# A change to a kernel

A Trainium2 kernel in Tile. Each change is traced through the code before it is run; then its result is given, and at the end why.

## The inputs

From the reference program:

~~~python
kernel_name = 'mk_gnn_resnorm_d4_gnn_r8_b444d9'
~~~

The reference program's inputs, by name, type and shape:

~~~text
x: float32 [12500, 128]
src: int32 [200000]
dst: int32 [200000]
edge_attr_32: float32 [200000, 32]
edge_attr_32_n2: float32 [200000, 32]
edge_attr_50: float32 [200000, 50]
edge_type_16: int32 [200000]
edge_weight: float32 [200000]
L0_gnn_fw1: float32 [50, 128]
L0_gnn_fb1: float32 [128]
L0_gnn_fw2: float32 [128, 128]
L0_gnn_fb2: float32 [128]
L0_gnn_aw1: float32 [128, 128]
L0_gnn_ab1: float32 [128]
L0_gnn_aw2: float32 [128, 128]
L0_gnn_ab2: float32 [128]
L0_gnn_ow1: float32 [128, 128]
L0_gnn_ob1: float32 [128]
L0_gnn_ow2: float32 [128, 128]
L0_gnn_ob2: float32 [128]
L2_gnn_W1: float32 [128, 128]
L2_gnn_b1: float32 [128]
L2_gnn_W2: float32 [128, 128]
L2_gnn_b2: float32 [128]
L3_gnn_weight: float32 [8, 128, 128]
L3_gnn_comp: float32 [16, 8]
L3_gnn_attn_w1: float32 [320, 128]
L3_gnn_attn_b1: float32 [128]
L3_gnn_attn_w2: float32 [128, 1]
L3_gnn_attn_b2: float32 [1]
L3_gnn_update: float32 [128, 128]
~~~

## The kernel

This version passes the check below. Parts that the changes do not touch are left out, as marked.

~~~python
from contextlib import ExitStack
import concourse.bass as bass
import concourse.tile as tile
from concourse import mybir
from concourse.masks import make_identity
from concourse._compat import with_exitstack
F32 = mybir.dt.float32
BF16 = mybir.dt.bfloat16
I32 = mybir.dt.int32
AF = mybir.ActivationFunctionType
OP = mybir.AluOpType
AX = mybir.AxisListType
PSUM = bass.MemoryType.PSUM
DRAM = bass.MemoryType.DRAM
P = 128
N = 12500
D = 128
E = 200000
NB = 98
NP = NB * P
NW = NP + P
GE = 512
J = GE // P
NG = -(-E // GE)
EP = NG * GE
T = NG * J
# ... lines 27 to 34 left out
HW = 5
# ... lines 36 to 40 left out
class Consts:
    def __init__(self, nc, pool):
        self.ident = pool.tile([P, P], F32, name="ident")
        make_identity(nc, self.ident)
        self.row = pool.tile([P, P], F32, name="row")
        nc.gpsimd.iota(self.row, pattern=[[1, P]], base=0, channel_multiplier=0,
                       allow_small_or_imprecise_dtypes=True)
        self.nodes = pool.tile([P, NB + 1], F32, name="nodes")
        nc.gpsimd.iota(self.nodes, pattern=[[P, NB + 1]], base=0, channel_multiplier=1,
                       allow_small_or_imprecise_dtypes=True)
        self.ones = pool.tile([P, P], F32, name="ones")
# ... lines 52 to 56 left out
        self.before = pool.tile([P, P], BF16, name="before")
# ... lines 58 to 68 left out
def load_const(nc, pool, ap, shape, name, queue=None):
# ... lines 70 to 91 left out
    for _ in range(HBATCHES):
# ... lines 93 to 104 left out
HK = HBATCHES * HS // P
class Edges:
    def __init__(self, tc, c, i, pool):
        self.nc, self.c, self.i = tc.nc, c, i
        self.at = pool.tile([P, T], I32, name="at")
        self.drel = pool.tile([P, T], F32, name="drel")
# ... lines 111 to 118 left out
    def load_more(self, pool, queue):
        self.w = pool.tile([P, T], F32, name="wgt")
        queue.dma_start(self.w, self.i["w_c"])
        self.rel = pool.tile([P, T], I32, name="rel")
        queue.dma_start(self.rel, self.i["rel_c"])
    def steps(self, wk, ps):
# ... lines 125 to 129 left out
        src = wk.tile([P, T], I32, name="src_in")
# ... lines 131 to 180 left out
        nc.vector.tensor_tensor(self.drel.rearrange("p (g j) -> p g j", j=J),
                                dst.rearrange("p (g j) -> p g j", j=J),
                                pb[:, :, None].to_broadcast([P, NG, J]), op=OP.subtract)
        yield
        most, least, good = one("most"), one("least"), one("good")
        nc.vector.tensor_reduce(most, self.drel, axis=AX.X, op=OP.max)
        yield
        whole, rest = E // P, E % P
        nc.vector.tensor_reduce(least, self.drel[:, :whole], axis=AX.X, op=OP.min)
        nc.vector.tensor_tensor(least[:rest], least[:rest], self.drel[:rest, whole:whole + 1], op=OP.min)
        yield
        nc.vector.tensor_scalar(good, most, float(P - 1), None, op0=OP.is_le)
        nc.vector.scalar_tensor_tensor(good, least, 0.0, good, op0=OP.is_ge, op1=OP.mult)
        nc.vector.tensor_tensor(over.rearrange("p (g j) -> p g j", j=J),
                                self.drel.rearrange("p (g j) -> p g j", j=J),
                                px[:, :, None].to_broadcast([P, NG, J]), op=OP.subtract)
# ... lines 197 to 199 left out
        nc.vector.scalar_tensor_tensor(good, most2, 0.0, good, op0=OP.is_le, op1=OP.mult)
# ... lines 201 to 205 left out
        nc.vector.scalar_tensor_tensor(good, most3, HW - 0.5, good, op0=OP.is_le, op1=OP.mult)
        nc.vector.scalar_tensor_tensor(good, least3, 0.0, good, op0=OP.is_ge, op1=OP.mult)
        pg = by_group("pb")
        nc.tensor.matmul(pg[0:1, 0:1], good, c.ones[:, 0:1], start=True, stop=True)
        yield
        hi = wk.tile([P, T], I32, name="node_hi")
        nc.vector.tensor_scalar(hi, src, 7, None, op0=OP.logical_shift_right)
        nc.vector.scalar_tensor_tensor(self.dense_key, hi[:, :HC], float(HW), self.dense_at, op0=OP.mult, op1=OP.add)
        yield
        nc.vector.tensor_scalar(src, src, P - 1, None, op0=OP.bitwise_and)
        nc.vector.tensor_copy(self.dense_lo, src[:, :HC])
        yield
        nc.vector.scalar_tensor_tensor(self.at, src, float(NB), hi, op0=OP.mult, op1=OP.add)
        yield
        nc.vector.scalar_tensor_tensor(fits_f, pg[0:1, 0:1], P - 0.5, far, op0=OP.is_ge, op1=OP.mult)
        nc.vector.tensor_mul(late, late, late)
        nc.vector.scalar_tensor_tensor(late, late, N * (GE / E) ** 2, base, op0=OP.mult, op1=OP.is_ge)
# ... lines 223 to 225 left out
        nc.vector.scalar_tensor_tensor(few, base[:, gs:gs + 1], P * HALF - 0.5, few, op0=OP.is_ge, op1=OP.mult)
        nc.vector.tensor_tensor(self.fits, few, fits_f, op=OP.mult)
def cols(g):
    return slice(g * J, (g + 1) * J)
# ... lines 230 to 236 left out
def one_hot(nc, c, pool, at, dtype, width=P, name="oh"):
    oh = pool.tile([P, J, width], dtype, name=name)
    nc.vector.tensor_tensor(oh, c.row[:, None, :width].to_broadcast([P, J, width]),
                            at[:, :, None].to_broadcast([P, J, width]), op=OP.is_equal)
    return oh
def one_hots(nc, c, oh, at):
    for j in range(J):
        nc.vector.tensor_scalar(oh[:, j, :], c.row, at[:, j:j + 1], None, op0=OP.is_equal)
    return oh
def one_hot_weighted(nc, c, oh, at, weight):
    for j in range(J):
        nc.vector.tensor_scalar(oh[:, j, :], c.row, at[:, j:j + 1], weight[:, j:j + 1],
                                op0=OP.is_equal, op1=OP.mult)
    return oh
class Sums:
    def __init__(self, nc, pool, tag):
        self.nc, self.pool, self.tag, self.bank, self.n = nc, pool, tag, None, 0
    def of(self, x, oh):
        if self.n % 4 == 0:
            self.bank = self.pool.tile([P, 4, P], F32, name="pa", tag=self.tag)
        pa = self.bank[:, self.n % 4, :]
        self.n += 1
        for j in range(J):
            self.nc.tensor.matmul(pa, x[:, j, :], oh[:, j, :], start=j == 0, stop=j == J - 1)
        return pa
class Bases:
    def __init__(self, engine, row, name, most=NP - 1):
        self.engine, self.row, self.name, self.most, self.of, self.n = engine, row, name, most, {}, 0
    def __getitem__(self, g):
        if g not in self.of:
            a = g - g % RL
            n = min(RL, self.row.shape[1] - a)
            self.n += 1
            regs = [self.engine.alloc_register(f"{self.name}{self.n}_{k}") for k in range(n)]
            self.engine.load(regs, self.row[0:1, a:a + n], bass_reorder=False)
# ... lines 272 to 274 left out
def add_window(nc, acc, pa, bases, g, width=P):
    to = acc[:, bass.ds(bases[g], width)]
    nc.vector.tensor_add(to, to, pa)
def twins(nc, c, pool, row, col, at, past, dtype):
    eq = pool.tile([P, J, P], dtype, name="eq")
    nc.vector.tensor_tensor(eq, row.rearrange("p (j e) -> p j e", j=J),
                            col[:, :, None].to_broadcast([P, J, P]), op=OP.is_equal)
    ahead = pool.tile([P, J, P], BF16, name="ahead")
    nc.vector.tensor_tensor(ahead, eq, c.before[:, None, :].to_broadcast([P, J, P]), op=OP.mult)
    n = pool.tile([P, J], F32, name="n_ahead")
    nc.vector.tensor_reduce(n, ahead, axis=AX.X, op=OP.add)
    off = pool.tile([P, J], F32, name="off")
    nc.vector.scalar_tensor_tensor(off, n, 0.0, past, op0=OP.is_gt, op1=OP.mult)
    to = pool.tile([P, J], I32, name="to")
    nc.vector.tensor_tensor(to, off, at, op=OP.add)
    return eq, to
def scatter_add(nc, accs, to, msg, first):
    for j in range(J):
        nc.gpsimd.indirect_dma_start(
            out=accs[(first + j) % len(accs)],
            out_offset=bass.IndirectOffsetOnAxis(ap=to[:, j:j + 1], axis=0),
            in_=msg[:, j, :], in_offset=None, compute_op=OP.add)
def fill_zero(zero, acc, queue, part=None):
    flat = acc.rearrange("(p r) d -> p (r d)", p=P)
    step = NW // ZF
    for k in range(ZF) if part is None else (part,):
        queue.dma_start(flat[:, k * step:(k + 1) * step], zero)
# ... lines 302 to 305 left out
class Norm:
    def __init__(self, tc, c, x, pool, name):
        self.nc, self.c, self.x, self.pool, self.name = tc.nc, c, x, pool, name
    def blocks(self, b0, n, apply_on_act=False):
# ... lines 310 to 316 left out
        nc.scalar.activation(rs, mv[:, :, 1], AF.Sqrt, bias=self.c.eps)
        nc.vector.reciprocal(rs, rs)
        if apply_on_act:
            off = self.pool.tile([P, n], F32, name=f"{self.name}_off", bufs=3)
            nc.vector.scalar_tensor_tensor(off, mv[:, :, 0], -1.0, rs, op0=OP.mult, op1=OP.mult)
        for b in range(n):
            xb = self.x[:, b0 + b, :]
            if apply_on_act:
                nc.scalar.activation(xb, xb, AF.Identity, bias=off[:, b:b + 1], scale=rs[:, b:b + 1])
                continue
            nc.vector.tensor_scalar(xb, xb, mv[:, b, 0:1], rs[:, b:b + 1], op0=OP.subtract, op1=OP.mult)
# ... lines 328 to 330 left out
def kernel_body(ctx: ExitStack, tc: tile.TileContext, i, out):
    nc = tc.nc
    consts = ctx.enter_context(tc.tile_pool(name="consts", bufs=1))
    dram = ctx.enter_context(tc.tile_pool(name="dram", bufs=1, space=DRAM))
    c = Consts(nc, consts)
    ed = Edges(tc, c, i, consts)
# ... lines 337 to 343 left out
    counts, weights = (dram.tile([HBATCHES * P, NB * HS], F32, name=f"dense_{n}") for n in ("counts", "weights"))
    general = [[dram.tile([NW, D], F32, name=f"general{n}_{k}") for k in range(K)] for n in range(3)]
    w = Weights()
    for n, shape in (("aw1", [D, D]), ("aw2", [D, D])):
        setattr(w, n, load_const(nc, consts, i[f"L0_gnn_{n}"], shape, n, nc.scalar))
    w.ab1 = load_const(nc, consts, column(i["L0_gnn_ab1"], D), [P, 1], "ab1", nc.scalar)
    w.ab2 = load_const(nc, consts, bcast(i["L0_gnn_ab2"], D), [P, D], "ab2", nc.scalar)
    for n, shape in (("fw1", [NDF, D]), ("fw2", [D, D]), ("ow1", [D, D]), ("ow2", [D, D])):
        setattr(w, n, load_const(nc, consts, i[f"L0_gnn_{n}"], shape, n, nc.scalar))
# ... lines 353 to 358 left out
    class Relations:
        STEP = 2 * 512
        def __init__(self, wk):
            self.comp = load_const(nc, wk, i["L3_gnn_compT"], [NBASIS, NREL], "comp", nc.scalar)
            self.flat = i["L3_gnn_weight"].rearrange("b d o -> b (d o)")
        def stretch(self, wk, ps, k):
            a = k * self.STEP
            wt = load_const(nc, wk, self.flat[:, a:a + self.STEP], [NBASIS, self.STEP], "wt", nc.scalar)
# ... lines 367 to 374 left out
    x = xp.tile([P, NB, D], F32, name="x")
    acc = xp.tile([P, NW], F32, name="acc")
    nc.vector.memset(acc, 0.0)
    deg = xp.tile([P, NB], F32, name="deg")
# ... lines 379 to 387 left out
    def mlp(ps, wk, a, w1, b1, w2, n):
        ph = ps.tile([P, 4, P], F32, name="ph")
        nc.tensor.matmul(ph[:, :n, :], w1, a, start=True, stop=True)
        h = wk.tile([P, 4, P], F32, name="h")
        nc.scalar.activation(h[:, :n], ph[:, :n], AF.Silu, bias=b1)
# ... lines 393 to 398 left out
    def spread(row, n):
        return row[:, None, :].to_broadcast([P, n, D])
    def nodes_in(wk, ps, fp, eps):
        fb2 = load_const(nc, fp, bcast(i["L0_gnn_fb2"], D, 1), [1, D], "fb2", nc.scalar)
        parts = groups_of(NB, 4)
        xts, hs, pos, xms = {}, {}, {}, {}
        edges = ed.steps(fp, eps)
# ... lines 406 to 415 left out
        for s in range(len(parts) + 4):
            if (k := s) < len(parts):
                n = parts[k][1]
                ph = hs[k] = ps.tile([P, 4, P], F32, name="ph", tag="ph")
                nc.tensor.matmul(ph[:, :n, :], w.aw1, xts.pop(k)[:, :n, :], start=True, stop=True)
                load(k + 5)
            if 0 <= (k := s - 1) < len(parts):
                n = parts[k][1]
                h = wk.tile([P, 4, P], F32, name="h", tag="h")
                nc.scalar.activation(h[:, :n], hs.pop(k)[:, :n], AF.Silu, bias=w.ab1)
# ... lines 426 to 437 left out
        for _ in edges:
            pass
        for k in range(3):
            part = fp.tile([1, J, D], BF16, name=f"fb2_part{k}")
            nc.vector.tensor_copy(part, fb2[:, None, :].to_broadcast([1, J, D]))
# ... lines 443 to 445 left out
    with tc.manual_schedule(), tc.tile_pool(name="n0", bufs=3) as wk, tc.tile_pool(name="prep", bufs=1) as fp, \
            tc.tile_pool(name="prep_ps", bufs=1, space=PSUM) as eps, tc.tile_pool(name="n0p", bufs=2, space=PSUM) as ps:
        nodes_in(wk, ps, fp, eps)
    for b0, n in reversed(groups_of(NB, 14)):
        nc.sync.dma_start(x[:, b0:b0 + n, :], i["x"].rearrange("p (b d) -> p b d", b=NB)[:, b0:b0 + n, :])
    def finish_steps(last_step, first, apart, lowest=0):
        at, free = {}, first
        for b in reversed(range(NB)):
            free = at[b] = max(free, NG - 1 - max(lowest, last_group_of(b)) + last_step)
            free += apart
        return at
# ... lines 457 to 475 left out
    def root(pool, mv):
        rs = pool.tile([P, 1], F32, name="rs", tag="rs")
        nc.scalar.activation(rs, mv[:, 1:2], AF.Sqrt, bias=c.eps)
        return rs
    def normed(pool, xb, mv, rs):
        nc.vector.reciprocal(rs, rs)
        off = pool.tile([P, 1], F32, name="off1", tag="off1")
        nc.vector.scalar_tensor_tensor(off, mv[:, 0:1], -1.0, rs, op0=OP.mult, op1=OP.mult)
        nc.scalar.activation(xb, xb, AF.Identity, bias=off, scale=rs)
    def row_block(table, b):
        return table[b * P:(b + 1) * P, :]
    def windows():
        with tc.manual_schedule():
            with tc.tile_pool(name="pa", bufs=3) as wk, tc.tile_pool(name="pas", bufs=4) as small, \
                    tc.tile_pool(name="pd", bufs=2) as dn, tc.tile_pool(name="pps", bufs=2, space=PSUM) as ps:
                layers_0_and_1(wk, small, dn, ps)
            with tc.tile_pool(name="pn", bufs=4) as wk, tc.tile_pool(name="pns", bufs=4) as small:
                nodes_1(wk, small)
            with tc.tile_pool(name="pb", bufs=2) as wk, tc.tile_pool(name="pbk", bufs=1) as kp, \
                    tc.tile_pool(name="pbs", bufs=4) as small, tc.tile_pool(name="pbps", bufs=2, space=PSUM) as ps:
# ... lines 496 to 498 left out
    def layers_0_and_1(wk, small, dn, ps):
        low_groups = least_group_of(HALF)
        low_blocks = -(-int(most_node(low_groups - 1) + P + 1) // P)
        dense = dn.tile([P, NB, HS], F32, name="dense", tag="dense", bufs=1)
# ... lines 503 to 507 left out
        before = fixed[:, 3, :]
        nc.vector.tensor_copy(before, c.before)
        group_sums = Sums(nc, ps, "pa")
        first_bases = Bases(nc.vector, ed.base, "first")
        def big(tag, bufs=3, dtype=F32, shape=None):
            return wk.tile(shape or [P, J, P], dtype, name=tag, tag=tag, bufs=bufs)
        blk = Blocks(finish_steps(13, 0, 3))
        bst = {b: {} for b in range(NB)}
# ... lines 516 to 521 left out
        def b_silu(b):
            h = bst[b]["h"] = small.tile([P, P], F32, name="hb", tag="hb", bufs=2)
            nc.scalar.activation(h, fixed[:, 0, :], AF.Silu, bias=w.ob1)
        def b_out(b):
            nc.tensor.matmul(fixed[:, 1, :], bst[b].pop("h"), w.ow2, start=True, stop=True)
        def b_add(b):
            xb = x[:, b, :]
            nc.vector.scalar_tensor_tensor(xb, xb, 2.0, fixed[:, 1, :], op0=OP.mult, op1=OP.add)
# ... lines 530 to 537 left out
                nc.sync.dma_start(row_block(upper, b), x[:, b, :])
            if b < low_blocks:
                nc.sync.dma_start(row_block(lower, b), x[:, b, :])
        for after, f in ((11, b_store), (8, b_norm), (7, b_root), (6, b_add), (4, b_out), (3, b_silu),
                         (1, b_hidden), (0, b_copy)):
            blk.stage(after, f)
        deg_row = acc[0:1, :]
        win_bases = Bases(nc.sync, ed.base, "second")
        deg_bases = Bases(nc.vector, ed.base, "degree")
        comp = small.tile([NBASIS, NREL], F32, name="comp", tag="comp", bufs=1)
        nc.scalar.dma_start(comp, i["L3_gnn_compT"])
        bases_of = i["L3_gnn_weight"].rearrange("b d o -> b (d o)")
        relation_at = {14 + 3 * k: k for k in range(D * D // 512)}
        srcs = {}
        SC = 64
        def sources(q):
            n = min(SC, T - q * SC)
            t = small.tile([P, SC], I32, name="src_i", tag="src_i", bufs=2)
            nc.sync.dma_start(t[:, :n], i["src_c"][:, q * SC:q * SC + n])
            f = small.tile([P, SC], F32, name="src_f", tag="src_f", bufs=2)
            nc.scalar.copy(f[:, :n], t[:, :n])
# ... lines 559 to 565 stand in the diff
            def group(stage, start=0):
                g = NG - 1 - (s - start - stage)
                return g if (GH if start else 0) <= g < NG else None
            if (g := group(0)) is not None:
                dts[g] = big("dt")[:NDF].rearrange("p j e -> p (j e)")
                nc.sync.dma_start(dts[g], i["dfT"][:, g * GE:(g + 1) * GE])
                if s % 7 != 3 and s > 20 and fill:
                    a, k = fill.pop(0)
                    fill_zero(zero, a, nc.sync, k)
            if (g := group(2)) is not None:
                phs[g] = ps.tile([P, GE], F32, name="ph", tag="ph")
                nc.tensor.matmul(phs[g], w.fw1, dts.pop(g), start=True, stop=True)
            if (g := group(3)) is not None:
                hs[g] = big("h").rearrange("p j e -> p (j e)")
                nc.scalar.activation(hs[g], phs.pop(g), AF.Silu, bias=w.fb1)
                xgs[g] = gather(nc, gp, tables[0], ed.at[:, cols(g)])
            if (g := group(5)) is not None:
                pw = pws[g] = ps.tile([P, J, D], F32, name="pw", tag="pw", bufs=3)
                nc.tensor.matmul(pw, w.ones3, w.fb2, start=True, stop=False)
                h = hs.pop(g)
                for j in range(J):
                    nc.tensor.matmul(pw[:, j, :], h[:, j * P:(j + 1) * P], w.fw2, start=False, stop=j == J - 1)
            if (g := group(8)) is not None:
                pas[g] = group_sums.of(ms.pop(g), ohs.pop(g))
            if (g := group(7)) is not None:
                ohs[g] = big("oh")
                one_hots(nc, c, ohs[g], ed.drel[:, cols(g)])
                ms[g] = big("m", 2)
# ... lines 594 to 600 stand in the diff
            if (g := group(5, L1)) is not None:
                add_window(nc, deg_row, fixed[0:1, 2, :], deg_bases, g)
            if (g := group(0, L1)) is not None:
                rows[g] = big("dt", dtype=I32)
                nc.sync.dma_start(rows[g].rearrange("p j e -> p (j e)"), i["src_r"][g:g + 1, :].to_broadcast([P, GE]))
                wins[g] = small.tile([P, D], F32, name="win", tag="win", bufs=7)
                table = upper if g >= low_groups else lower
# ... lines 608 to 624 stand in the diff
                    nc.tensor.matmul(pc[:, j, :], oh[:, j, :], eq[:, j, :], start=True, stop=True)
            if (g := group(6, L1)) is not None:
                pm = pms[g] = ps.tile([P, J, D], F32, name="ph", tag="ph")
                cnt, win = cnts.pop(g), wins.pop(g)
                for j in range(J):
                    nc.tensor.matmul(pm[:, j, :], cnt[:, j, :], win, start=True, stop=True)
            if (g := group(4, L1)) is not None:
                oh = pairs.pop(g)[:, 0]
                for j in range(J):
                    nc.tensor.matmul(fixed[0:1, 2, :], c.one_b, oh[:, j, :], start=j == 0, stop=j == J - 1)
            if (g := group(7, L1)) is not None:
                msg = gp.tile([P, J, D], F32, name="xg", tag="xg")
                nc.scalar.copy(msg, pms.pop(g))
                msgs[g] = msg
            if (g := group(8, L1)) is not None:
                scatter_add(nc, sums, tos.pop(g), msgs.pop(g), (NG - 1 - g) * J)
            t = s - L1
            if t in relation_at:
                k = relation_at[t]
                rel[k] = wt = big("dt", shape=[NBASIS, 512])
                nc.scalar.dma_start(wt, bases_of[:, k * 512:(k + 1) * 512])
            if t - 2 in relation_at:
                k = relation_at[t - 2]
                wt = rel[k]
                rel[k] = pr = ps.tile([NREL, 512], F32, name="pa", tag="pa")
                nc.tensor.matmul(pr, comp, wt, start=True, stop=True)
            if t - 3 in relation_at:
                k = relation_at[t - 3]
                wr = big("h", shape=[NREL, 512])
                nc.scalar.copy(wr, rel.pop(k))
# ... lines 655 to 661 left out
    class DenseSteps:
        def __init__(self, dn, ps, dense, s):
            self.dn, self.ps, self.dense = dn, ps, dense
            self.key = dn.tile([P, NB * HW], F32, name="dense_row", tag="dense_row", bufs=1)
            nc.gpsimd.iota(self.key, pattern=[[1, NB * HW]], base=0, channel_multiplier=0,
                           allow_small_or_imprecise_dtypes=True)
            self.offs = Bases(nc.vector, ed.dense_off, "dense_off", HS - HW)
            self.degs = Bases(nc.vector, ed.dense_base, "dense_deg")
            self.rows = Bases(nc.sync, ed.dense_base, "dense_win")
            self.taken, self.given = {}, {}
            self.made, self.sums, self.ones = {}, {}, {}
            self.chunk, self.line, self.turned, self.at, self.out = {}, {}, {}, {}, {}
            for kind in (0, 1):
                for b, units in enumerate(DENSE):
                    k = 0
                    while k < len(units):
                        n = 2 if k + 1 < len(units) and units[k][1] + units[k + 1][1] <= 4 else 1
                        for u in units[k:k + n]:
                            self.later(self.given, s, self.make, kind, u)
                            self.later(self.given, s + 1, self.multiply, kind, u)
                            self.later(self.taken, s + 2, self.add, kind, u)
# ... lines 683 to 689 left out
            self.nodes = dn.tile([P, HK, D], F32, name="dense_x", tag="dense_x", bufs=1)
            self.later(self.given, start - 3, self.load_rows)
            for k, h in enumerate(reversed(range(NB))):
# ... lines 693 to 705 left out
        def give(self, s, fixed, deg_row):
            self.row, self.deg_row = fixed[0:1, 0, :HW], deg_row
            for f, args in sorted(self.given.pop(s, ()), key=lambda fa: fa[0] == self.make):
                f(*args)
        def tile(self, tag, n, dtype, bufs=4):
            t = self.dn.tile([P, n * (4 // mybir.dt.size(dtype))], dtype, name=tag, tag=tag, bufs=bufs)
            return t[:, :n]
        def make(self, kind, unit):
            c0, n = unit
            dtype = F32 if kind else BF16
            made = self.made[c0] = []
            for col in range(c0, c0 + n):
                lo = self.tile("dense_lo", P, dtype)
                nc.vector.tensor_scalar(lo, c.row, ed.dense_lo[:, col:col + 1], None, op0=OP.is_equal)
                hi = self.tile("dense_hi", J * P, dtype)[:, :NB * HW]
                if kind:
                    nc.vector.tensor_scalar(hi, self.key, ed.dense_key[:, col:col + 1], ed.dense_w[:, col:col + 1],
                                            op0=OP.is_equal, op1=OP.mult)
                else:
                    nc.vector.tensor_scalar(hi, self.key, ed.dense_key[:, col:col + 1], None, op0=OP.is_equal)
                made.append((lo, hi))
            if not kind:
                ones = self.ones[c0] = self.dn.tile([P, J, HW], BF16, name="dense_one", tag="dense_one", bufs=4)
                for j in range(n):
                    nc.vector.tensor_scalar(ones[:, j, :], c.row[:, :HW], ed.dense_at[:, c0 + j:c0 + j + 1], None,
                                            op0=OP.is_equal)
        def multiply(self, kind, unit):
            c0, n = unit
            pk = self.sums[c0] = self.ps.tile([P, NB * HW], F32, name="pw", tag="pw", bufs=3)
            for j, (lo, hi) in enumerate(self.made.pop(c0)):
                nc.tensor.matmul(pk, lo, hi, start=j == 0, stop=j == n - 1)
        def add(self, kind, unit):
            c0, n = unit
            to = self.dense[:, :, bass.ds(self.offs[c0], HW)]
            nc.vector.tensor_tensor(to, to, self.sums.pop(c0).rearrange("p (h n) -> p h n", n=HW), op=OP.add)
            if not kind:
                ones = self.ones.pop(c0)
                for j in range(n):
                    nc.tensor.matmul(self.row, c.one_b, ones[:, j, :], start=j == 0, stop=j == n - 1)
                add_window(nc, self.deg_row, self.row, self.degs, c0, HW)
# ... lines 746 to 750 left out
        def load_rows(self):
            for b, units in enumerate(DENSE):
                k = b * HS % P
                nc.sync.dma_start(self.nodes[k:k + HS, b * HS // P, :],
                                  lower[bass.ds(self.rows[units[0][0]], HS), :])
        def load(self, h):
            self.chunk[h // 2] = self.dn.tile([P, HBATCHES, 2, HS], F32, name="dense_in", tag="dense_in")
            nc.sync.dma_start(self.chunk[h // 2].rearrange("p b h n -> p b (h n)"), dense_part(counts, h, 2))
        def line_up(self, h):
            self.line[h] = self.dn.tile([P, HBATCHES, HS], F32, name="dense_line", tag="dense_line")
            nc.scalar.copy(self.line[h], self.chunk[h // 2][:, :, h % 2, :])
            if h % 2 == 0:
                self.chunk.pop(h // 2)
        def turn(self, h):
            line = self.line.pop(h).rearrange("p b n -> p (b n)")
            pt = self.turned[h] = self.ps.tile([P, HK, P], F32, name="pa", tag="pa")
            for k in range(HK):
                nc.tensor.transpose(pt[:, k, :], line[:, k * P:(k + 1) * P], c.ident)
        def copy(self, h):
            self.at[h] = self.dn.tile([P, HK, P], F32, name="dense_t", tag="dense_t")
            nc.scalar.copy(self.at[h], self.turned.pop(h))
        def product(self, h):
            at = self.at.pop(h)
            po = self.out[h] = self.ps.tile([P, D], F32, name="pa", tag="pa")
            for k in range(HK):
# ... lines 776 to 789 stand in the diff
        return to
    def nodes_1(wk, small):
        nc.gpsimd.memset(acc[0:1, :], 0.0)
        parts = groups_of(NB, 4)
        loaded, mvs, rss = {}, {}, {}
        def load(q):
            if q < len(parts):
                b0, n = parts[q]
                loaded[q] = [wk.tile([P, J, D], F32, name=f"sum{k}", tag=f"sum{k}")[:, :n] for k in range(K)]
                for k in range(K):
                    nc.sync.dma_start(loaded[q][k], by_partition(sums[k])[:, b0:b0 + n, :])
        for q in range(3):
            load(q)
        for s in range(len(parts) + 3):
            load(s + 3)
            if (q := s) < len(parts):
                b0, n = parts[q]
                xs, c3 = x[:, b0:b0 + n, :], loaded.pop(q)
                nc.gpsimd.tensor_add(c3[1], c3[1], c3[2])
                nc.vector.tensor_add(xs, xs, c3[0])
                loaded[q, 1] = c3[1]
            if 0 <= (q := s - 1) < len(parts):
# ... lines 812 to 821 left out
                nc.scalar.activation(rs[:, :n], mv[:, :n, 1], AF.Sqrt, bias=c.eps)
            if 0 <= (q := s - 2) < len(parts):
# ... lines 824 to 827 left out
                nc.vector.scalar_tensor_tensor(off[:, :n], mv[:, :n, 0], -1.0, rs[:, :n], op0=OP.mult, op1=OP.mult)
                for b in range(n):
                    nc.scalar.activation(xs[:, b, :], xs[:, b, :], AF.Identity, bias=off[:, b:b + 1], scale=rs[:, b:b + 1])
                nc.scalar.dma_start(by_partition(tables[2])[:, b0:b0 + n, :], xs)
    def layers_2_and_3(wk, kp, small, ps):
        def const(ap, shape, name):
            return load_const(nc, kp, ap, shape, name, nc.scalar)
        ed.load_more(kp, nc.scalar)
        w1, w2 = const(i["L2_gnn_W1T"], [D, D], "w1"), const(i["L2_gnn_W2T"], [D, D], "w2")
        bias = const(bcast(i["L2_gnn_b1"], D), [P, D], "bias")
# ... lines 838 to 843 left out
        def part(tag, bufs=1):
# ... lines 845 to 847 left out
        nc.gpsimd.tensor_add(bias, bias, b2)
        nodes = ps.tile([P, 4, P], F32, name="nodes", tag="nodes", bufs=1)
        blk = Blocks(finish_steps(7, 0, 3, GH))
        bst = {b: {} for b in range(NB)}
        into = rel_table.rearrange("(p b r) d -> b p r d", r=NREL, p=P)
        def b_turn(b):
# ... lines 854 to 856 left out
            nc.tensor.transpose(nodes[:, 0, :], x[:, b, :], c.ident)
        def b_turned(b):
            t = bst[b]
            t["xt"] = part("xt")
            nc.scalar.copy(t["xt"], nodes[:, 0, :])
# ... lines 862 to 866 left out
        def b_out(b):
            t = bst[b]
            nc.tensor.matmul(nodes[:, 1, :], t.pop("a"), w1, start=True, stop=False)
            nc.tensor.matmul(nodes[:, 1, :], t.pop("m"), w2, start=False, stop=True)
        def b_leak(b):
            t = bst[b]
            h = part("h")
            nc.vector.tensor_add(h, nodes[:, 1, :], bias)
            nc.vector.scalar_tensor_tensor(h, h, 0.2, h, op0=OP.mult, op1=OP.max)
# ... lines 876 to 881 left out
        def b_again(b):
            nc.tensor.transpose(nodes[:, 2, :], x[:, b, :], c.ident)
            nc.sync.dma_start(row_block(table3, b), x[:, b, :])
            bst[b]["deg"] = part("deg", 2)
            nc.sync.dma_start(bst[b]["deg"], deg_d[:, b * P:(b + 1) * P].to_broadcast([P, P]))
        def b_turned_again(b):
            t = bst[b]
            t["x3"] = part("x3")
            nc.scalar.copy(t["x3"], nodes[:, 2, :])
        def b_relations(b, r):
            t = bst[b]
            if r:
                nc.tensor.matmul(nodes[:, 3, :], up, t["x3"], start=True, stop=True)
# ... lines 895 to 897 left out
        def b_rows(b, r):
# ... lines 899 to 903 left out
            if r:
                nc.vector.tensor_mul(acc[:, b * P:(b + 1) * P], nodes[:, 3, :], t.pop("deg"))
        for after, f in ((13, lambda b: b_rows(b, 8)), (12, lambda b: b_rows(b, 0)),
                         (11, lambda b: b_relations(b, 8)), (10, lambda b: b_relations(b, 0)),
                         (9, b_turned_again), (8, b_again), (7, b_norm), (6, b_root), (5, b_leak), (3, b_out),
                         (2, b_parts), (1, b_turned), (0, b_turn)):
            blk.stage(after, f)
        third, group_sums = Bases(nc.vector, ed.base, "third"), Sums(nc, ps, "pa")
        rows_done = T
        def relation_rows(until):
            nonlocal rows_done
            nc.vector.scalar_tensor_tensor(ed.at[:, until:rows_done], ed.at[:, until:rows_done], float(NREL),
                                           ed.rel[:, until:rows_done], op0=OP.mult, op1=OP.add)
            rows_done = until
        dense_sums = ps.tile([P, HBATCHES, HS], F32, name="dense_sums", tag="dense_sums", bufs=1)
        dense_rows = Bases(nc.vector, ed.dense_base, "dense_third")
# ... lines 920 to 923 left out
        load_dense(NB - 2)
        load_dense(NB - 4)
        def dense_step(s):
            h = NB - 1 - s
# ... lines 928 to 935 left out
        while s < NG - GH + 7 or s <= blk.end:
            def group(stage):
                g = NG - 1 - (s - stage)
                return g if GH <= g < NG else None
            if (g := group(0)) is not None:
                xgs[g] = gather(nc, gp, tables[2], ed.at[:, cols(g)])
                ohs[g] = one_hot_weighted(nc, c, buffer("oh", 5), ed.drel[:, cols(g)], ed.w[:, cols(g)])
            if (g := group(2)) is not None:
                pas[g] = group_sums.of(xgs.pop(g), ohs.pop(g))
            if (g := group(6)) is not None:
                add_window(nc, acc, pas.pop(g), third, g)
            dense_step(s)
            if s % 16 == 0 and s >= 32 and (g := NG - 1 - (s - 16)) > 0:
# ... lines 949 to 953 left out
        attention_of_relations(kp, small, nodes, alpha)
        blk = Blocks(finish_steps(7, 0, 1))
        nst = {b: {} for b in range(NB)}
# ... lines 957 to 963 left out
        def c_add(b):
            xb = x[:, b, :]
            nc.vector.scalar_tensor_tensor(xb, nst[b].pop("ps"), 0.0, xb, op0=OP.max, op1=OP.add)
# ... lines 967 to 974 left out
        for after, f in ((6, c_store), (5, c_norm), (4, c_root), (3, c_add), (1, c_turn), (0, c_copy)):
            blk.stage(after, f)
        fourth, group_sums = Bases(nc.vector, ed.base, "fourth"), Sums(nc, ps, "pa")
        att_done = T
        def attention(until):
            nonlocal att_done
            n, to = att_done - until, ed.w[:, until:att_done]
            for r in range(NREL):
                one = small.tile([P, AC], F32, name="att", tag="att", bufs=2)[:, :n] if r else to
                nc.vector.tensor_scalar(one, ed.rel[:, until:att_done], float(r), alpha[:, r:r + 1],
                                        op0=OP.is_equal, op1=OP.mult)
# ... lines 986 to 989 left out
        while s < NG + 7 or s <= blk.end:
            def group(stage):
                g = NG - 1 - (s - stage)
                return g if 0 <= g < NG else None
            if (g := group(0)) is not None:
                xgs[g] = gather(nc, gp, rel_table, ed.at[:, cols(g)])
            if (g := group(1)) is not None:
                if g * J < att_done:
                    attention(max(0, att_done - AC))
                ohs[g] = one_hot_weighted(nc, c, buffer("oh", 5), ed.drel[:, cols(g)], ed.w[:, cols(g)])
            if (g := group(2)) is not None:
                pas[g] = group_sums.of(xgs.pop(g), ohs.pop(g))
            if (g := group(6)) is not None:
# ... lines 1003 to 1005 left out
    def attention_of_relations(kp, small, pn, alpha):
# ... lines 1007 to 1032 left out
        nc.scalar.activation(ht, pn[:, 2, :NREL], AF.Relu, bias=ba)
        nc.tensor.matmul(pn[:NREL, 3, 0:1], ht, wv, start=True, stop=True)
        al = small.tile([NREL, 1], F32, name="al", tag="al", bufs=1)
        nc.scalar.activation(al, pn[:NREL, 3, 0:1], AF.Sigmoid, bias=bv)
        nc.tensor.matmul(pn[:, 3, NREL:2 * NREL], al.to_broadcast([NREL, P]), c.ident[:NREL, :NREL],
                         start=True, stop=True)
        nc.vector.tensor_copy(alpha, pn[:, 3, NREL:2 * NREL])
    def filters(ps, wk, dt, h_name="h"):
        ph = ps.tile([P, GE], F32, name="ph")
        nc.tensor.matmul(ph, w.fw1, dt, start=True, stop=True)
        h = wk.tile([P, GE], F32, name=h_name)
        nc.scalar.activation(h, ph, AF.Silu, bias=w.fb1)
# ... lines 1045 to 1056 left out
    def any_order(message, keys, key, accs, rows=None):
        with tc.tile_pool(name="gl", bufs=2) as ld, tc.tile_pool(name="gw", bufs=2) as wk, \
                tc.tile_pool(name="gps", bufs=1, space=PSUM) as ps, tc.For_i(0, NG, 1) as it:
            row = ld.tile([P, GE], I32, name="row")
            nc.sync.dma_start(row, keys[bass.ds(it, 1), :].to_broadcast([P, GE]))
            col = wk.tile([P, J], I32, name="col")
            nc.vector.tensor_copy(col, key[:, bass.ds(it * J, J)])
            at = wk.tile([P, J], I32, name="at_key")
            nc.vector.tensor_copy(at, (key if rows is None else rows)[:, bass.ds(it * J, J)])
            past = wk.tile([P, J], F32, name="past")
            nc.vector.tensor_scalar(past, at, -1.0, c.nodes[:, NB:NB + 1], op0=OP.mult, op1=OP.add)
            eq, to = twins(nc, c, wk, row, col, at, past, F32)
            m = message(it, ld, wk, ps)
            pm = ps.tile([P, J, D], F32, name="pm")
            for j in range(J):
                nc.tensor.matmul(pm[:, j, :], eq[:, j, :], m[:, j, :], start=True, stop=True)
# ... lines 1073 to 1075 left out
    def rows_of(it, wk, table, idx, name):
        at = wk.tile([P, J], I32, name=f"at_{name}")
        nc.vector.tensor_copy(at, idx[:, bass.ds(it * J, J)])
        return gather(nc, wk, table, at, name)
    def weighted(it, wk, xg, weight):
# ... lines 1081 to 1083 left out
        nc.vector.tensor_tensor(m, xg, ww[:, :, None].to_broadcast([P, J, D]), op=OP.mult)
        return m
    def collect(accs):
        with tc.tile_pool(name="kl", bufs=2) as ld, tc.tile_pool(name="kps", bufs=2, space=PSUM) as ps:
            for b0, n in groups_of(NB, 2):
# ... lines 1089 to 1098 left out
    def load_dst(pool):
# ... lines 1100 to 1102 left out
        nc.vector.tensor_scalar(less, dst, 0.0, float(NP), op0=OP.is_lt, op1=OP.mult)
        nc.vector.tensor_tensor(dst, less, dst, op=OP.add)
        return dst
    def layer0_any():
        with tc.tile_pool(name="gz", bufs=1) as zp:
# ... lines 1108 to 1111 left out
        def message(it, ld, wk, ps):
            dt = ld.tile([NDF, GE], F32, name="dt")
            nc.sync.dma_start(dt, i["dfT"][:, bass.ds(it * GE, GE)])
            return filtered(ps, wk, filters(ps, wk, dt), rows_of(it, wk, tables[0], ed.at, "xg"))
        with tc.tile_pool(name="dk", bufs=1) as kp:
            any_order(message, i["dst_r"], load_dst(kp), general[0])
        collect(general[0])
    def layer1_any():
        with tc.tile_pool(name="dk", bufs=1) as kp:
# ... lines 1121 to 1123 left out
            src = kp.tile([P, T], I32, name="src")
            nc.sync.dma_start(src, i["src_c"])
            any_order(message, i["src_r"], src, sums, ed.at)
        with tc.tile_pool(name="wr", bufs=2) as wk, tc.tile_pool(name="wrp", bufs=2, space=PSUM) as ps:
# ... lines 1128 to 1130 left out
    def layer2_any():
        def message(it, ld, wk, ps):
            return weighted(it, wk, rows_of(it, wk, tables[2], ed.at, "xg"), ed.w)
        with tc.tile_pool(name="dk", bufs=1) as kp:
            any_order(message, i["dst_r"], load_dst(kp), general[1])
        collect(general[1])
        with tc.tile_pool(name="qw", bufs=1) as wk, tc.tile_pool(name="qh", bufs=3) as hot, tc.tile_pool(name="qps", bufs=1, space=PSUM) as ps:
# ... lines 1138 to 1145 left out
            pd = ps.tile([P, NB], F32, name="pd")
            for g in range(NG):
                lo = one_hot(nc, c, hot, dlo[:, cols(g)], BF16, name="ohlo")
                hi = one_hot(nc, c, hot, dhi[:, cols(g)], BF16, width=NB, name="ohhi")
                for j in range(J):
                    nc.tensor.matmul(pd, lo[:, j, :], hi[:, j, :], start=g == 0 and j == 0,
                                     stop=g == NG - 1 and j == J - 1)
            nc.vector.tensor_copy(deg, pd)
    def layer3_any(row_of, alpha):
        def message(it, ld, wk, ps):
            return weighted(it, wk, rows_of(it, wk, rel_table, row_of, "xg"), weight)
        with tc.tile_pool(name="dk", bufs=1) as kp:
# ... lines 1158 to 1164 left out
    def nodes0():
        with tc.tile_pool(name="m0", bufs=3) as wk, tc.tile_pool(name="m0s", bufs=1) as sp, \
                tc.tile_pool(name="m0p", bufs=2, space=PSUM) as ps:
# ... lines 1168 to 1176 left out
    def nodes1():
        with tc.tile_pool(name="m1", bufs=3) as wk, tc.tile_pool(name="m1s", bufs=1) as sp:
# ... lines 1179 to 1189 left out
    def nodes2(alpha):
        with tc.tile_pool(name="m2", bufs=2) as wk, tc.tile_pool(name="m2s", bufs=1) as sp, \
                tc.tile_pool(name="m2p", bufs=1, space=PSUM) as ps:
            w1 = load_const(nc, sp, i["L2_gnn_W1T"], [D, D], "w1")
            w2 = load_const(nc, sp, i["L2_gnn_W2T"], [D, D], "w2")
            bias = load_const(nc, sp, bcast(i["L2_gnn_b1"], D), [P, D], "bias")
# ... lines 1196 to 1288 left out
    def nodes3():
        with tc.tile_pool(name="m3s", bufs=1) as sp, tc.tile_pool(name="m3p", bufs=3, space=PSUM) as ps:
# ... lines 1291 to 1302 left out
    def any_edges():
        with tc.tile_pool(name="gf", bufs=1) as fp:
            ed.load_more(fp, nc.sync)
            any_layers()
    def any_layers():
# ... lines 1308 to 1313 left out
        with tc.tile_pool(name="at", bufs=1) as ap:
# ... lines 1315 to 1321 left out
    with tc.If(fits > 0) as arm:
        with tc.tile_pool(name="xg", bufs=7) as gp:
# ... lines 1324 to 1332 left out
def laid_out(inputs):
# ... lines 1334 to 1345 left out
    src = padded(a["src"], EP, NP - 1)
# ... lines 1347 to 1366 left out
~~~

## The check

Each version is built for the chip and then run in the instruction-level simulator with its race detector on. The run must end, and the outputs must be finite and agree with the reference within bounds. A version can fail by a data race, a semaphore race, a deadlock, NaN or inf, wrong values, a read of memory that it has not written, or a refusal by the build. The simulator fills memory that was never written with NaN and refuses most reads of bytes that still belong to an earlier tile. Tile gives a tile its slot at its first write; tiles of one tag take their slots in the order in which the code first writes them, while other ready work may be reordered; a deadlock over slots is found when the kernel is built. The race detector takes semaphore waits and drains, with what follows from them, as order. Queue order serves between TensorE's matmuls and transposes, except in the row-tile case below; on another engine it does not order a compute instruction's write after an earlier compute instruction's read, whatever the distance. It also counts as data races, when nothing orders them, two engines on one PSUM bank and 32-partition quadrant, reads included; two matmuls from different row tiles of one tiling mode into one bank and quadrant; and two Pool instructions in which different Q7 cores both read or both write the same 16 partitions, the cores being counted from each operand's start partition. A wait on an engine's compute instruction covers its earlier compute instructions. Most reads of SBUF or PSUM bytes last written under another tensor's name are refused, padding included.

## Change 1, to the kernel above

~~~diff
--- before.py
+++ after.py
@@ -559,7 +559,7 @@
             srcs[q] = f
         L1 = NG + 1
         dts, hs, xgs, ms, ohs, phs, pws, pas = ({} for _ in range(8))
-        rows, wins, pairs, tos, pcs, cnts, pms, msgs, rel = ({} for _ in range(9))
+        rows, wins, pairs, pasts, tos, pcs, cnts, pms, msgs, rel = ({} for _ in range(10))
         s = 0
         todo = DenseSteps(dn, ps, dense, L1 + 19)
         while s < L1 + NG - GH + 10 or s <= blk.end or s <= todo.end:
@@ -594,7 +594,7 @@
                 nc.vector.tensor_mul(ms[g], pws.pop(g), xgs.pop(g))
             if (g := group(12)) is not None:
                 add_window(nc, acc, pas.pop(g), first_bases, g)
-            if (g := group(4, L1)) is not None:
+            if (g := group(5, L1)) is not None:
                 cnts[g] = big("h")
                 nc.scalar.copy(cnts[g], pcs.pop(g))
             todo.take(s)
@@ -608,17 +608,20 @@
                 nc.sync.dma_start(wins[g], table[bass.ds(win_bases[g], P), :])
                 if g * J // SC not in srcs:
                     sources(g * J // SC)
+            if (g := group(3, L1)) is not None:
+                tos[g] = twins_by_group(small, big("m", 2, dtype=BF16, shape=[P, 2, J, P])[:, 0], pairs[g][:, 1],
+                                        before, pasts.pop(g), ed.at[:, cols(g)])
             if (g := group(2, L1)) is not None:
                 if s <= NG + 6:
                     pair = dn.tile([P, 2, J, P], BF16, name="dense_hi", tag="dense_hi", bufs=4)
                 else:
                     pair = big("oh", dtype=BF16, shape=[P, 2, J, P])
                 pairs[g] = pair
-                one_hots(nc, c, pair[:, 0], ed.drel[:, cols(g)])
                 k = g * J % SC
-                tos[g] = twins_by_column(small, big("m", 2), pair[:, 1], rows.pop(g), before,
-                                         srcs[g * J // SC][:, k:k + J], ed.at[:, cols(g)])
-            if (g := group(3, L1)) is not None:
+                one_hots_on_act(pair, rows.pop(g), ed.drel[:, cols(g)], srcs[g * J // SC][:, k:k + J])
+                pasts[g] = small.tile([P, J], F32, name="past", tag="past")
+                nc.scalar.activation(pasts[g], ed.at[:, cols(g)], AF.Identity, bias=c.nodes[:, NB:NB + 1], scale=-1.0)
+            if (g := group(4, L1)) is not None:
                 oh, eq = pairs[g][:, 0], pairs[g][:, 1]
                 pc = pcs[g] = ps.tile([P, J, P], F32, name="pw", tag="pw", bufs=3)
                 for j in range(J):
@@ -776,14 +779,17 @@
                 nc.tensor.matmul(po, at[:, k, :], self.nodes[:, k, :], start=k == 0, stop=k == HK - 1)
         def add_rows(self, h):
             nc.vector.tensor_add(x[:, h, :], x[:, h, :], self.out.pop(h))
-    def twins_by_column(small, ahead, eq, row, before, src, at):
+    def one_hots_on_act(pair, row, at, src):
         for j in range(J):
-            nc.vector.tensor_scalar(eq[:, j, :], row[:, j, :], src[:, j:j + 1], None, op0=OP.is_equal)
-            nc.vector.tensor_tensor(ahead[:, j, :], eq[:, j, :], before, op=OP.mult)
+            nc.scalar.activation(pair[:, 0, j, :], c.row, AF.Abs, bias=at[:, j:j + 1], scale=-1.0)
+        for j in range(J):
+            nc.scalar.activation(pair[:, 1, j, :], row[:, j, :], AF.Abs, bias=src[:, j:j + 1], scale=-1.0)
+        flat = pair.rearrange("p a j e -> p (a j e)")
+        nc.scalar.activation(flat, flat, AF.Relu, bias=c.ones[:, 0:1], scale=-1.0)
+    def twins_by_group(small, ahead, eq, before, past, at):
+        nc.vector.tensor_tensor(ahead, eq, before[:, None, :].to_broadcast([P, J, P]), op=OP.mult)
         n = small.tile([P, J], F32, name="n_ahead", tag="n_ahead")
         nc.vector.tensor_reduce(n, ahead, axis=AX.X, op=OP.add)
-        past = small.tile([P, J], F32, name="past", tag="past")
-        nc.vector.tensor_scalar(past, at, -1.0, c.nodes[:, NB:NB + 1], op0=OP.mult, op1=OP.add)
         nc.vector.scalar_tensor_tensor(n, n, 0.0, past, op0=OP.is_gt, op1=OP.mult)
         to = small.tile([P, J], I32, name="to", tag="to", bufs=9)
         nc.vector.tensor_tensor(to, n, at, op=OP.add)
~~~

### Trace

1. Hunks in order.
- Hunk one adds the dict `pasts`.
- Hunk two moves the `cnts` copy (tag "h", reads a "pw" bank) from stage 4 to stage 5.
- Hunk three adds a stage 3 that makes `tos[g]` from an "m" tile, `before` in PSUM and `pasts`. It turns stage 2 into ScalarE work (`one_hots_on_act`, `past`, read of `rows` in tag "dt") and moves the `pc` matmuls from stage 3 to stage 4.
- Hunk four replaces `twins_by_column` by `one_hots_on_act` and `twins_by_group`.

2. Is the arithmetic right? Abs of `at - row` is 0 on a match and at least 1 otherwise. Rounding to bf16 keeps nonzero differences at 1 or more. Relu of `1 - d` then gives exactly 1 or 0. `past = Identity(-at + nodes)` holds integers far below 2^24. The `to` result is unchanged.

3. Are the operands legal? ScalarE reads `c.row`, the int32 `rows`, and [P,1] fp32 biases in SBUF. `flat` rearranges one contiguous [P,2,J,P] bf16 tile, 2048 bytes, and is read and written element for element. In `twins_by_group`, `eq` is in SBUF and `before` is the only PSUM input. The reduction goes from bf16 to an fp32 `n`. `c.ones[:, 0:1]` is also used as a matmul operand in `steps`, so it is written before this loop. No operand rule is broken.

4. Do stages and dicts agree? At step s the code runs the stage 5 copy, stage 0, stage 3, stage 2, stage 4 (`pc`), stage 6, then the second stage 4 (`pairs.pop`). `pasts[g]` is made one step before its pop and `pcs[g]` one step before its copy. `cnts[g]` is made at stage 5 and popped at stage 6. The degree matmul at stage 4 and `add_window` at stage 5 stay as they were. Every key exists when popped.

5. Do the pairs fit? Layer 0 uses "oh" until s = NG+6, and pairs of s = NG+3 to NG+6 take the four "dense_hi" slots. From NG+7 a pair lives through stages 2, 3 and 4. The new pair takes the slot of the pair made three steps back, last read in the previous step. Three "oh" buffers suffice. Printed dense work begins from L1+19, long after those four pairs.

6. "m" has two buffers. At s = NG+4, layer 0 allocates `ms` and stage 3 allocates `ahead`. At NG+5 stage 8 multiplies the old `ms` before stage 7 takes its slot, and the `ahead` slot was read in the step that made it. "pw" has three: the layer 0 tile of NG+4 is read at NG+6, `pc` of NG+5 takes the slot of NG+2, and `pc` of NG+6 takes the slot of NG+3, read at NG+5. `past` and `to` have room too.

7. Now "dt", with three buffers. Its reader of `rows` was VectorE and is now ScalarE. With t = s - L1, `rows(t)` is written by `nc.sync.dma_start` and read at t+2. The relation tile `wt` of t0 = 14+3k, k = 0..31, is also "dt", and is read by the matmul of t0+2. Order at t0 = 38: rows(37), rows(38), wt(38), then rows(39). At the DMA of rows(39) the three slots are held by rows(37), rows(38) and wt(38). The DMA therefore needs rows(37) released, and rows(37) is read at stage 2 of t = 39, later in the code than the DMA. The old code had this wait too, toward VectorE. Can the new reader reach its read?

8. What precedes that read on ScalarE? NG = 391, so g = 390 - t, and `sources` covers SC/J = 16 groups. It is called at stage 0 when `g * J // SC` changes: g = 390 at t = 0, g = 383 at t = 7, then t = 23, 39, 55, and so on. At t = 39, g = 351 and 351*4//64 = 21, while g = 352 gave 22. So `sources(21)` is called at exactly t = 39, where rows(39) waits.

9. Queue by queue at t = 39:
- Sync: DMA of rows(39), DMA of the window, then `nc.sync.dma_start(t[:, :n], i["src_c"]...)`.
- ScalarE: `nc.scalar.copy(f[:, :n], t[:, :n])`, then at stage 2 the Abs activations that read rows(37).

The rows(39) DMA waits for the Abs activations. These stand behind the copy on ScalarE. The copy waits for the `src_i` DMA, which stands behind the rows(39) DMA on the sync queue. If the sync queue keeps the order of the code, the later DMA cannot pass. This is a cycle of four waits.

10. Did the old code close it? There rows(37) was read by `tensor_scalar` on VectorE. That engine needed the old chunk `srcs[22]`, copied at t = 23, and nothing behind the sync queue's head. The ScalarE copy waited alone, so no cycle existed. The change of reading engine creates it.

11. Do other trips matter? At t = 23 a new `wt` comes only after the read, and wt(20) was released at t = 22, so no wait arises. At t = 55 = t0+2 with t0 = 53, rows(53), rows(54) and wt(53) hold the slots and the same cycle would form. At t = 7 no relation tile exists. GH is not shown, but the relation steps run past t = 107, so t = 39 is plausibly in range.

12. Can reordering save it? The block is under `tc.manual_schedule()`, whose engine order appears to be that of the code. If the scheduler let the ready `src_i` DMA pass the waiting rows(39) DMA, the cycle would vanish. This is the doubt that remains.

13. Weighing: values, operands, PSUM banks and the other tags hold. The one fault found is the slot cycle in "dt" at t = 39, through sync and ScalarE, which the build would find. The forecast is a deadlock, with some chance of a pass if the order is relaxed.

Verdict before the run: it deadlocks (chance of passing: 35 in 100).

### Result

The version deadlocked.

~~~text
DeadlockException: Deadlock detected!
Tile dt_19835 (needed by I-19836, InstDMACopy from kernel.py::605) is waiting for a slot of tag 'dt' (without tag= or offset=, a tile's tag is its name) of pool 'pa' (bufs=3); all of that tag's slots are held by dt_19709, dt_19776, dt_19827.
Tile ph_19923 (needed by I-19924, InstMatmult from kernel.py::633) is waiting for a slot of tag 'ph' (without tag= or offset=, a tile's tag is its name) of pool 'pps' (bufs=2); all of that tag's slots are held by ph_19804, ph_19868.
If the tiles on a line above must be live at the same time, raise bufs= for their tag or give some of them another tag.
  line 1369, in kernel: with tile.TileContext(nc) as tc:
~~~

## Trying a fix

Steps 7 to 9 found it: `dt_19835` is the `rows` tile of t = 39, held off by `dt_19709`, `dt_19776` and `dt_19827`. The `ph` line follows from the stalled ScalarE. A repair must put the `sources` copy behind the Abs reads; a fourth "dt" buffer would cost space.

~~~diff
--- before.py
+++ after.py
@@ -607,6 +607,4 @@
                 table = upper if g >= low_groups else lower
                 nc.sync.dma_start(wins[g], table[bass.ds(win_bases[g], P), :])
-                if g * J // SC not in srcs:
-                    sources(g * J // SC)
             if (g := group(3, L1)) is not None:
                 tos[g] = twins_by_group(small, big("m", 2, dtype=BF16, shape=[P, 2, J, P])[:, 0], pairs[g][:, 1],
@@ -622,4 +620,6 @@
                 pasts[g] = small.tile([P, J], F32, name="past", tag="past")
                 nc.scalar.activation(pasts[g], ed.at[:, cols(g)], AF.Identity, bias=c.nodes[:, NB:NB + 1], scale=-1.0)
+            if (g := group(0, L1)) is not None and g * J // SC not in srcs:
+                sources(g * J // SC)
             if (g := group(4, L1)) is not None:
                 oh, eq = pairs[g][:, 0], pairs[g][:, 1]
~~~

ScalarE now reads rows(37) before it waits for the `src_i` load, so the "dt" slot comes free at t = 39, and likewise at t = 55, 87 and 103. A chunk made at step t is first used at t + 2, so both `src_f` buffers still suffice. No tile grows. The remaining risk is another cycle through left-out dense or block work, or a fault that the build error hid; both look small. Chance of passing: 80 in 100.

The patched version passed the check.

The run confirms that moving the `sources` call behind stage 2 is enough for the build and the check; the patched version was not run on a chip. It cures the fault and keeps the whole change, but the chunk copy starts later in ScalarE's order. "must" is too strong: the `rows` load could follow stage 2 too.

## Why change 1 failed

The rule, from the message and Tile's slot behaviour, is that a load that is the first write of its tile, when all of the tag's slots are held, waits until some tile of its tag is released. The relation tile wt(38) could also have served, but its matmul comes at t = 40, behind pm(40). That one waits for a "ph" slot held by pm(38) and pm(39), and pm(38)'s copy stood behind the stalled ScalarE copy. Before the change, VectorE's read of `rows` did not queue there.

On a chip. The build stops while the instructions are being ordered, so no program exists and nothing reaches a chip.

The trace in hindsight. The forecast of a deadlock was right. Steps 7 to 9 decided it: the slots at t = 39, `sources(21)` in the same step, and the ScalarE order.

Step 7's "The DMA therefore needs rows(37) released" is too strong, and step 9's "a cycle of four waits" is incomplete: the trace never followed the other two holders, rows(38), which ScalarE reads only at t = 40, and wt(38).

Step 11 says for t = 55 "the same cycle would form". That is likely false, though no run isolates it: wt(53)'s matmul comes at t = 55, and pm(55) needs only pm(53)'s copy, made at t = 54, so that slot can come free. By the printed code t = 87 repeats the pattern of t = 39, with wt(86), if the unprinted `GH` leaves that step in range. The patched version passed with both steps reordered in the same way.

Step 12's doubt is settled: no reordering saved the build. Step 11's range of t rested on the unprinted GH.

To carry over. When a tile's reader moves to another engine, list what stands before the new read on that engine, and check whether any of it waits, directly or through other work, for something queued behind the write that waits for the tile's slot. Follow every holder of the slots, not only the oldest.
